# A change to a kernel

A Trainium2 kernel in raw Bass. Each change is traced through the code before it is run; then its result is given, and at the end why.

## The inputs

The reference program's inputs, by name, type and shape:

~~~text
x: float32 [4, 512, 256]
fside_16xSxS_0: float32 [16, 512, 512]
cond_64: float32 [4, 64]
mask_BxS_bk0: bool [4, 512]
mask_BxS_bf1: bool [4, 512]
L0_cond_g_in: float32 [256]
L0_cond_null_attn_bias: float32 [16]
L0_cond_Wq: float32 [256, 1024]
L0_cond_Wkv: float32 [256, 128]
L0_cond_Wo: float32 [1024, 256]
L0_cond_g_out: float32 [256]
L0_ffn_weight: float32 [256, 256]
L1_cond_g_norm: float32 [256]
L1_cond_Wq: float32 [256, 1024]
L1_cond_Wkv: float32 [256, 128]
L1_cond_q_scale: float32 [64]
L1_cond_k_scale: float32 [64]
L1_cond_null_attn_bias: float32 [16]
L1_cond_w0: float32 [1, 256]
L1_cond_b0: float32 [256]
L1_cond_g0: float32 [256]
L1_cond_w1: float32 [256, 256]
L1_cond_b1: float32 [256]
L1_cond_g1: float32 [256]
L1_cond_w2: float32 [256, 16]
L1_cond_b2: float32 [16]
L1_cond_Wout: float32 [1024, 256]
L1_cond_g_out: float32 [256]
L1_ffn_w_router: float32 [256, 8]
L1_ffn_w1: float32 [8, 256, 1024]
L1_ffn_w2: float32 [8, 1024, 256]
L1_ffn_bias: float32 [1, 1, 256]
L2_cond_wt: float32 [8, 256]
L2_cond_wg: float32 [8, 64]
L2_cond_w_gate: float32 [8, 256, 128]
L2_cond_w_up: float32 [8, 256, 128]
L2_cond_w_down: float32 [8, 128, 256]
L2_cond_sw_gate: float32 [256, 256]
L2_cond_sw_up: float32 [256, 256]
L2_cond_sw_down: float32 [256, 256]
L2_ffn_Wr: float32 [256, 8]
L2_ffn_W1: float32 [8, 256, 1024]
L2_ffn_W2: float32 [8, 1024, 256]
L3_cond_g_norm: float32 [256]
L3_cond_Wq: float32 [256, 1024]
L3_cond_Wkv: float32 [256, 128]
L3_cond_q_scale: float32 [64]
L3_cond_k_scale: float32 [64]
L3_cond_null_attn_bias: float32 [16]
L3_cond_w0: float32 [1, 256]
L3_cond_b0: float32 [256]
L3_cond_g0: float32 [256]
L3_cond_w1: float32 [256, 256]
L3_cond_b1: float32 [256]
L3_cond_g1: float32 [256]
L3_cond_w2: float32 [256, 16]
L3_cond_b2: float32 [16]
L3_cond_Wout: float32 [1024, 256]
L3_cond_g_out: float32 [256]
L3_ffn_gate_w: float32 [8, 256]
L3_ffn_w1: float32 [8, 256, 512]
L3_ffn_w2: float32 [8, 512, 256]
L3_ffn_w3: float32 [8, 256, 512]
~~~

## The kernel

This version passes the check below. Parts that the changes do not touch are left out, as marked.

~~~python
from contextlib import ExitStack, contextmanager
import concourse.bass as bass
from concourse import mybir
F32 = mybir.dt.float32
BF16 = mybir.dt.bfloat16
I32 = mybir.dt.int32
U8 = mybir.dt.uint8
ALU = mybir.AluOpType
ACT = mybir.ActivationFunctionType
AX = mybir.AxisListType
ds = bass.ds
P = 128
B, S, D = 4, 512, 256
T = B * S
# ... lines 15 to 17 left out
H, DH = 16, 64
HP = H // 2
E = 8
EPS = 1e-5
NEG = -1e30
REV = 640
class Memory:
    cleared = []
# ... lines 26 to 30 left out
    def release(self):
        for semaphore in Memory.cleared:
# ... lines 33 to 35 left out
        Memory.cleared = self.semaphores
    def sb(self, name, shape, dt=F32):
        return self.stack.enter_context(self.nc.sbuf_tensor(f"{self.prefix}_{name}", shape, dt))
    def ps(self, name, shape, dt=F32):
        return self.stack.enter_context(self.nc.psum_tensor(f"{self.prefix}_{name}", shape, dt))
    def sem(self, name):
        self.semaphores.append(self.nc.alloc_semaphore(name=f"{self.prefix}_{name}"))
        return self.semaphores[-1]
# ... lines 44 to 66 left out
def row(ap_1d, partitions=P):
    n = ap_1d.shape[0]
    return ap_1d.rearrange("(a n) -> a n", a=1).to_broadcast([partitions, n])
def make_constants(nc, c, x):
    with ExitStack() as stack:
        m = Memory(nc, stack, "const")
        filled = m.sem("filled")
        done = m.sem("done")
        block = stack.enter_context(nc.Block())
        @block.sync
        def _(sp):
            sp.dma_start(c.x[:], x.rearrange("b (t p) d -> p (b t) d", p=P)).then_inc(c.x_loaded, 16)
        @block.gpsimd
        def _(pool):
# ... lines 81 to 94 stand in the diff
        J = range(len(layers))
        def each(name, shape, dt=F32):
            return [m.sb(f"{name}{j}", shape, dt) for j in J]
        w0, b0, g0, b1, g1 = (each(n, [P, D]) for n in ("w0", "b0", "g0", "b1", "g1"))
        w1, w2, b2 = each("w1", [P, KD, D]), each("w2", [P, KD, H]), each("b2", [H, 1])
        dist_i, dist = m.sb("dist_i", [P, QT], I32), m.sb("dist", [P, QT])
        hid, act, act_t = each("hid", [P, QT, D]), each("act", [P, QT, D]), each("act_t", [P, KD, S])
        stats, mv = each("stats", [P, QT, 6]), each("mv", [P, QT, 2])
        out_row = each("out_row", [H, REV])
        t_ps = [m.ps(f"t_ps{j}", [P, KD, S]) for j in J]
        h_ps = [m.ps(f"h_ps{j}", [P, QT, D]) for j in J]
        o_ps = [h_ps[j][0:H, 0:S // D, :].rearrange("p t d -> p (t d)") for j in J]
        loaded = [m.sem(f"loaded{j}") for j in J]
        rev_stored = [m.sem(f"rev_stored{j}") for j in J]
        names = "dist_made link mv_ready rooting rstd_ready pre_ready act_ready t_ready t_copied h_ready o_ready row_ready".split()
        (dist_made, link_s, mv_ready, rooting, rstd_ready, pre_ready, act_ready, t_ready, t_copied, h_ready, o_ready, row_ready) = (m.sem(x) for x in names)
# ... lines 111 to 113 left out
        def _(sp):
            for j, (w, _) in enumerate(layers):
                for dst, src in ((w0, w["w0"].rearrange("a n -> (a n)")), (b0, w["b0"]), (g0, w["g0"]), (b1, w["b1"]), (g1, w["g1"])):
                    sp.dma_start(dst[j][:], row(src)).then_inc(loaded[j], 16)
# ... lines 118 to 126 left out
        def _(pool):
            pool.iota(dist_i[:], pattern=[[-P, QT]], base=S - 1, channel_multiplier=-1).then_inc(dist_made, 1)
            for n in range(2):
                for j in J:
                    pool.wait_ge(mv_ready, QT * (N * n + j + 1))
                    inverse_root(pool, c, mv[j][:, :, 1], ALU.add, EPS, rooting, N * n + j + 1, rstd_ready)
        @block.vector
        def _(dve):
            linked = [0]
            def link(ins):
                linked[0] += 1
                ins.then_inc(link_s, 1)
                dve.wait_ge(link_s, linked[0])
            def statistics(j):
                for t in range(QT):
                    nc.vector.bn_stats(stats[j][:, t, :], hid[j][:, t, :]).then_inc(link_s, 1)
                linked[0] += QT
                dve.wait_ge(link_s, linked[0])
                for t in range(QT):
                    nc.vector.bn_aggr(mv[j][:, t, :], stats[j][:, t, :]).then_inc(mv_ready, 1)
            def normalise(n, j, g):
                dve.wait_ge(rstd_ready, N * n + j + 1)
                for t in range(QT):
                    nc.vector.tensor_scalar(hid[j][:, t, :], hid[j][:, t, :], mv[j][:, t, 0:1], mv[j][:, t, 1:2],
                                            ALU.subtract, ALU.mult).then_inc(link_s, 1)
                linked[0] += QT
                dve.wait_ge(link_s, linked[0])
                nc.vector.tensor_tensor(hid[j][:], hid[j][:], g[:].unsqueeze(1).to_broadcast([P, QT, D]), ALU.mult).then_inc(pre_ready, 1)
# ... lines 155 to 160 left out
            for j in J:
                nc.vector.memset(out_row[j][:, S:REV], NEG).then_inc(row_ready, 1)
            for j in J:
                dve.wait_ge(loaded[j], 16 * 8)
                for t in range(QT):
                    nc.vector.scalar_tensor_tensor(out=hid[j][:, t, :], in0=w0[j][:], scalar=dist[:, t:t + 1], in1=b0[j][:],
                                                   op0=ALU.mult, op1=ALU.add).then_inc(link_s, 1)
                linked[0] += QT
                dve.wait_ge(link_s, linked[0])
# ... lines 170 to 174 left out
            for j in J:
                dve.wait_ge(h_ready, j + 1)
                dve.wait_ge(act_ready, j + 1)
                link(nc.vector.tensor_tensor(hid[j][:], h_ps[j][:], b1[j][:].unsqueeze(1).to_broadcast([P, QT, D]), ALU.add))
# ... lines 179 to 183 left out
            for j in J:
                dve.wait_ge(o_ready, j + 1)
                nc.vector.tensor_scalar(out_row[j][:, 0:S], o_ps[j], b2[j][:, 0:1], None, ALU.add).then_inc(row_ready, 1)
# ... lines 187 to 218 left out
NULLS = 2 * DH + H
def attention_inputs(nc, c, l, w, cond, mask, stack, block):
    cosine = l != 0
# ... lines 222 to 224 left out
    wq = m.sb("wq", [P, KD, H * DH])
    mask_w = m.sb("mask_w", [P, T // 4], mybir.dt.uint32)
    mask_u = mask_w[:].bitcast(U8)
    null_bias = m.sb("null_bias", [P, H])
    null_k, nsq, nn = m.sb("null_k", [P, DH]), m.sb("nsq", [P, DH]), m.sb("nn", [P, 1])
    qs, ks = m.sb("qs", [P, DH]), m.sb("ks", [P, DH])
    stats, mv = m.sb("stats", [P, B, QT, 6]), m.sb("mv", [P, B, QT, 2])
    xn = c.h
    kf, ksq, kn = m.sb("kf", [P, B, QT, DH]), m.sb("ksq", [P, QT, DH]), m.sb("kn", [P, B, QT])
    kdup = [m.sb(f"kdup{n}", [P, QT, 2, DH]) for n in range(2)]
    sq = [m.sb(f"sq{n}", [P, H, DH]) for n in range(2)]
    q_sb = [m.sb(f"q_sb{n}", [P, H, DH]) for n in range(4)] if cosine else None
    qn = m.sb("qn", [P, NT, H])
# ... lines 238 to 250 stand in the diff
        sp.dma_start(g[:], w["g"].rearrange("(k p) -> p k", p=P)).then_inc(loaded, 16)
        sp.dma_start(null_k[:], row(cond[0:1, :].rearrange("a d -> (a d)"))).then_inc(loaded, 16)
        if cosine:
            sp.dma_start(qs[:], row(w["q_scale"])).then_inc(loaded, 16)
# ... lines 255 to 268 stand in the diff
        if cosine:
            pool.wait_ge(null_summed, 1)
            inverse_root(pool, c, nn[:], ALU.max, 1e-24, null_floored, 1, null_root)
        pool.wait_ge(loaded, 16 * n_loads)
        for b in range(B):
            if cosine:
                for j in range(QT):
                    t = QT * b + j
                    pool.wait_ge(q_summed, t + 1)
                    inverse_root(pool, c, qn[:, t, :], ALU.max, 1e-24, q_floored, t + 1, q_root)
                    if j == 1:
                        pool.wait_ge(k_summed, b + 1)
                        inverse_root(pool, c, kn[:, b, :], ALU.max, 1e-24, k_floored, b + 1, k_root)
                    pool.wait_ge(q_root, t + 1)
                    pool.wait_ge(kv_read, 3 * (b + 1))
                    pool.tensor_tensor(nulls_of(b, j), nulls_of(b, j), qn[:, t, :], ALU.mult).then_inc(nsn_scaled, 1)
                    pool.wait_ge(nsn_scaled, t + 1)
                    pool.tensor_tensor(nulls_of(b, j), nulls_of(b, j), null_bias[:], ALU.subtract).then_inc(nsn_ready, 1)
            else:
                pool.wait_ge(kv_read, 3 * (b + 1))
                for j in range(QT):
                    pool.tensor_tensor(nulls_of(b, j), nulls_of(b, j), null_bias[:], ALU.subtract).then_inc(nsn_ready, 1)
        pool.wait_ge(nsn_ready, NT)
    @block.vector
    def _(dve):
        linked = [0]
        def link(ins):
            linked[0] += 1
            ins.then_inc(link_s, 1)
            dve.wait_ge(link_s, linked[0])
        def null_and_mask():
            dve.wait_ge(loaded, 16 * n_loads)
            if cosine:
                nc.vector.tensor_tensor(nsq[:], null_k[:], null_k[:], ALU.mult).then_inc(link_s, 1)
                nc.vector.scalar_tensor_tensor(out=ks[:], in0=qs[:], scalar=8.0, in1=ks[:], op0=ALU.mult, op1=ALU.mult).then_inc(link_s, 1)
# ... lines 304 to 314 stand in the diff
            flat = wq[:].rearrange("p k (h d) -> p (k h) d", d=DH)
            pair = null_k[:].unsqueeze(1).to_broadcast([P, H, DH])
            for k in range(KD):
                link(nc.vector.scalar_tensor_tensor(out=sq[k][:], in0=flat[:, H * k:H * (k + 1), :], scalar=-1.0 if cosine else -DH ** -0.5, in1=pair,
                                                    op0=ALU.mult, op1=ALU.mult))
                nc.vector.tensor_reduce(wkv[:, k, 2 * DH:], sq[k][:], AX.X, ALU.add).then_inc(wn_ready, 1)
        def statistics(b):
            if l == 0:
                dve.wait_ge(c.x_loaded, 16)
            for t in range(QT):
                nc.vector.bn_stats(stats[:, b, t, :], c.x[:, QT * b + t, :]).then_inc(link_s, 1)
            linked[0] += QT
            dve.wait_ge(link_s, linked[0])
            for t in range(QT):
                nc.vector.bn_aggr(mv[:, b, t, :], stats[:, b, t, :]).then_inc(mv_ready, 1)
        def normalise(b):
            dve.wait_ge(rstd_ready, b + 1)
            for t in range(QT):
                nc.vector.tensor_scalar(xn[:, QT * b + t, :], c.x[:, QT * b + t, :], mv[:, b, t, 0:1], mv[:, b, t, 1:2],
                                        ALU.subtract, ALU.mult).then_inc(xn_ready, 1)
        def square_keys(b):
            dve.wait_ge(kv_read, 3 * (b + 1))
            link(nc.vector.tensor_tensor(ksq[:], kf[:, b, :, :], kf[:, b, :, :], ALU.mult))
            nc.vector.tensor_reduce(kn[:, b, :], ksq[:], AX.X, ALU.add).then_inc(k_summed, 1)
            dve.wait_ge(k_summed, b + 1)
        def keys(b):
            dve.wait_ge(kv_read, 3 * (b + 1))
            if cosine:
                dve.wait_ge(k_root, b + 1)
                link(nc.vector.tensor_tensor(kf[:, b, :, :], kf[:, b, :, :], kn[:, b, :].unsqueeze(2).to_broadcast([P, QT, DH]), ALU.mult))
            if b >= 2:
                dve.wait_ge(kt_ready, b - 1)
            for n in range(2):
                if cosine:
                    nc.vector.tensor_tensor(kdup[b % 2][:, :, n, :], kf[:, b, :, :], ks[:].unsqueeze(1).to_broadcast([P, QT, DH]), ALU.mult).then_inc(kdup_ready, 1)
                else:
                    nc.vector.tensor_scalar(kdup[b % 2][:, :, n, :], kf[:, b, :, :], DH ** -0.5, None, ALU.mult).then_inc(kdup_ready, 1)
        def sum_q(t):
            dve.wait_ge(q_squared, t + 1)
            nc.vector.tensor_reduce(qn[:, t, :], sq[t % 2][:], AX.X, ALU.add).then_inc(q_summed, 1)
        def keep_q(t):
            dve.wait_ge(q_copied, t + 1)
            dve.wait_ge(q_root, t + 1)
            nc.vector.tensor_tensor(q_sb[t % 4][:], q_sb[t % 4][:], qn[:, t, :].unsqueeze(2).to_broadcast([P, H, DH]), ALU.mult).then_inc(q_kept, 1)
        def take_qt(n):
            b, i = wide_q[n]
            dve.wait_ge(q_ready, n + 1)
            nc.vector.tensor_copy(c.qt[:, i, S * b:S * (b + 1)], q_ps[n // 2 % 2][:, n % 2, :]).then_inc(qt_copied_v, 1)
# ... lines 363 to 369 left out
        for b in range(B):
            if cosine:
# ... lines 372 to 395 left out
    def _(a):
        def take_xt(b):
            a.wait_ge(xt_ready, b + 1)
            for k in range(KD):
                nc.scalar.activation(c.xt[:, k, S * b:S * (b + 1)], x_ps[:, k, :], ACT.Copy, scale=g[:, k:k + 1]).then_inc(xt_copied, 1)
        def take_kv(b):
            a.wait_ge(kv_ready, b + 1)
            kv = x_ps[:].rearrange("p k s -> p (k s)").rearrange("p (k s) -> p k s", k=KD)[:, :, 0:2 * NULLS].rearrange("p k (t n) -> p k t n", n=NULLS)
            nc.scalar.activation(kf[:, b, :, :].rearrange("p (k t) d -> p k t d", k=KD), kv[:, :, :, 0:DH], ACT.Copy).then_inc(kv_read, 1)
            nc.scalar.activation(c.v[:, QT * b:QT * (b + 1), :].rearrange("p (k t) d -> p k t d", k=KD), kv[:, :, :, DH:2 * DH], ACT.Copy).then_inc(kv_read, 1)
            nc.scalar.activation(c.nsn[:, b, :, :].rearrange("p (k t) d -> p k t d", k=KD), kv[:, :, :, 2 * DH:], ACT.Copy).then_inc(kv_read, 1)
        def take_kt(b):
            a.wait_ge(kt_ready, b + 1)
            nc.scalar.activation(c.kt[:, b, :], x_ps[:, 0, :], ACT.Copy).then_inc(kt_copied, 1)
        def take_q(t):
# ... lines 411 to 417 left out
            else:
                a.wait_ge(wn_ready, KD)
            nc.scalar.activation(sq[t % 2][:].rearrange("p h d -> p (h d)"), flat, ACT.Square).then_inc(q_squared, 1)
        def turned_q(t):
            a.wait_ge(qt_ready, t + 1)
            nc.scalar.activation(c.qt[:, :, P * t:P * (t + 1)], qt_ps[:], ACT.Copy).then_inc(qt_copied_a, 1)
        def take_qt(n):
            b, i = wide_q[n]
            a.wait_ge(q_ready, n + 1)
            nc.scalar.activation(c.qt[:, i, S * b:S * (b + 1)], q_ps[n // 2 % 2][:, n % 2, :], ACT.Copy).then_inc(qt_copied_a, 1)
        a.wait_ge(loaded, 16 * n_loads)
# ... lines 429 to 456 left out
        a.wait_ge(kt_copied, B)
    @block.tensor
    def _(pe):
        def turn_x(b):
            pe.wait_ge(xn_ready, QT * (b + 1))
            if b:
                pe.wait_ge(kv_read, 3 * b)
# ... lines 464 to 466 left out
            last.then_inc(xt_ready, 1)
        def project_kv(b):
            pe.wait_ge(wn_ready, KD)
            if b:
                pe.wait_ge(kt_copied, b)
            for t in range(QT):
                tok = slice(S * b + t * P, S * b + (t + 1) * P)
                for k in range(KD):
                    last = nc.tensor.matmul(x_ps[:, t // 2, NULLS * (t % 2):NULLS * (t % 2 + 1)], c.xt[:, k, tok], wkv[:, k, :], start=(k == 0), stop=(k == KD - 1))
            last.then_inc(kv_ready, 1)
        def turn_k(b):
            pe.wait_ge(kdup_ready, 2 * (b + 1))
            pe.wait_ge(kv_read, 3 * (b + 1))
            if b + 1 < B:
                pe.wait_ge(xt_copied, KD * (b + 2))
            for t in range(QT):
                last = nc.tensor.transpose(x_ps[:, 0, t * P:(t + 1) * P], kdup[b % 2][:, t, :, :].rearrange("p n d -> p (n d)"), c.ident[:])
            last.then_inc(kt_ready, 1)
        def project_q(t):
# ... lines 486 to 488 left out
            for n in range(2):
                for k in range(KD):
                    last = nc.tensor.matmul(q_ps[t % 2][:, n, :], c.xt[:, k, P * t:P * (t + 1)], wq[:, k, S * n:S * (n + 1)], start=(k == 0), stop=(k == KD - 1))
# ... lines 492 to 499 left out
        def project_qt(n):
# ... lines 501 to 503 left out
            for k in range(KD):
                last = nc.tensor.matmul(q_ps[n // 2 % 2][:, n % 2, :], wq[:, k, P * i:P * (i + 1)], c.xt[:, k, S * b:S * (b + 1)], start=(k == 0), stop=(k == KD - 1))
            last.then_inc(q_ready, 1)
        pe.wait_ge(loaded, 16 * n_loads)
        turn_x(0)
        for b in range(B):
            pe.wait_ge(xt_copied, KD * (b + 1))
            if cosine:
# ... lines 512 to 531 left out
        if cosine:
            for t in (NT - 2, NT - 1):
                turn_q(t)
def rounds(engine, n, one):
    one(0, True, False)
    with engine.Fori(1, n - 1) as i:
        one(i, False, False)
    one(n - 1, False, True)
def counted(engine, value):
    return value if isinstance(value, int) else engine.to_reg(value)
def attention(nc, c, l, bias_of, causal_select):
    cosine = l != 0
    ORDER = (0, 3, 1, 2)
# ... lines 545 to 550 stand in the diff
            bias = [[m.sb(f"bias{n}{hh}", [P, S]) for hh in range(2)] for n in range(2)]
        else:
# ... lines 553 to 558 stand in the diff
        rb_sb = m.sb("rb_sb", [P, B, P])
        s_ps = [m.ps(f"s_ps{n}", [P, S]) for n in range(3)]
# ... lines 561 to 569 stand in the diff
        steps = [(i, q, b) for i in range(HP) for q in ORDER for b in range(B)]
        def bias_ap(i, q, hh):
            return bias[i % 2][hh][:, P * (QT - 1 - q):S] if cosine else bias[i % 2][hh][q][:]
        def turn_of(p):
            return p + max(0, (p - 2) // B)
        def turn_of_sums(G):
            return min((B + 1) * G + B + 2, NP + G)
        def turned_tile(e, blocks):
            return t_ps[e % 2][:, :, 0:blocks, :].rearrange("p n c s -> p c n s")
        def pt_and_turned(p):
            blocks = 2 * (steps[p][1] + 1)
            return pt[p % 4][:, 0:P * blocks].rearrange("p (c n s) -> p c n s", n=2, s=DH), turned_tile(turn_of(p), blocks)
        def group_ap(tile, G):
            i, q, _ = steps[B * G]
            return tile[:, :, q, 2 * i:2 * i + 2]
        def taken_by_vector(p):
            return steps[p][1] == 0 or p % 2 == 1
        @block.sync
        def _(sp):
            if cosine:
                sp.wait_ge(c.bands_stored, 32)
            for i in range(HP):
                if i >= 2:
                    sp.wait_ge(s_read, 2 * ROUND * (i - 1))
                if cosine:
                    for hh in range(2):
                        sp.dma_start(bias[i % 2][hh][:], bias_of(i, hh)).then_inc(bias_loaded[i % 2][0], 16)
                else:
                    for q in ORDER:
                        for hh in range(2):
                            sp.dma_start(bias[i % 2][hh][q][:], bias_of(i, hh, q)).then_inc(bias_loaded[i % 2][q], 16)
        @block.gpsimd
        def _(pool):
            def select(i, q):
                if causal_select:
                    pool.wait_ge(bias_loaded[i % 2][q], 32 * (i // 2 + 1))
                    for hh in range(2):
# ... lines 607 to 623 stand in the diff
                pool.tensor_copy(rexp[:], group_ap(rinv, G).unsqueeze(3).to_broadcast([P, B, 2, DH])).then_inc(rexp_ready, 1)
                pool.tensor_tensor(group_ap(c.p_null, G), group_ap(c.p_null, G), group_ap(rinv, G), ALU.mult).then_inc(null_out, 1)
            pool.wait_ge(null_out, NG)
        @block.vector
        def _(dve):
            def largest(p):
                i, q, b = steps[p]
                n = P * (q + 1)
                if p % B == 0:
                    if causal_select:
                        dve.wait_ge(bias_ready, 2 * (p // B + 1))
                    elif p % ROUND == 0:
                        dve.wait_ge(bias_loaded[i % 2][0], 32 * (i // 2 + 1))
                for hh in range(2):
                    h = 2 * i + hh
# ... lines 639 to 645 stand in the diff
                dve.wait_ge(turned, 2 * (e + 1))
                if p >= 4:
                    dve.wait_ge(pv_done, p - 3)
                nc.vector.tensor_copy(*pt_and_turned(p)).then_inc(t_copied[e % 2], 1)
            def invert(G):
                dve.wait_ge(sum_ready, G + 1)
                nc.vector.reciprocal(group_ap(rinv, G), group_ap(rsum, G)).then_inc(rinv_ready, 1)
            def put_out(G):
                i, q, _ = steps[B * G]
                e = turn_of_sums(G)
                dve.wait_ge(t_copied[e % 2], e // 2 + 1)
                dve.wait_ge(pv_done, B * (G + 1))
                nc.vector.tensor_tensor(c.out_t[:, i, :].rearrange("p (b q s) -> p b q s", b=B, q=QT)[:, :, q, :],
                                        o_ps[:], rb_sb[:], ALU.mult).then_inc(out_ready, 1)
            largest(0)
            for p in range(NP + B + 1):
                if p + 1 < NP:
# ... lines 663 to 665 left out
                if 2 <= p < NP + 2 and taken_by_vector(p - 2):
# ... lines 667 to 669 left out
            dve.wait_ge(out_ready, NG)
        @block.scalar
        def _(a):
            def exponentials(p):
                i, q, b = steps[p]
                n = P * (q + 1)
                for hh in range(2):
                    h = 2 * i + hh
                    a.wait_ge(s_read, 2 * p + hh + 1)
                    if p >= 4 and hh == 0:
                        a.wait_ge(turned, 2 * (turn_of(p - 4) + 1))
                    nc.scalar.activation(pr[p % 4][:, hh, 0:n], sc[p % 4][:, hh, 0:n], ACT.Exp, scale=-1.0, bias=nmax[:, b, q, h:h + 1],
                                         accum_out=rsum[:, b, q, h:h + 1]).then_inc(p_ready, 1)
            def null_keys(G):
                a.wait_ge(null_less, G + 1)
                nc.scalar.activation(group_ap(c.p_null, G), group_ap(c.p_null, G), ACT.Exp).then_inc(null_ready, 1)
            def take_pt(p):
                e = turn_of(p)
                a.wait_ge(turned, 2 * (e + 1))
                if p >= 4:
                    a.wait_ge(pv_done, p - 3)
                nc.scalar.activation(*pt_and_turned(p), ACT.Copy).then_inc(t_copied[e % 2], 1)
            def take_rb(G):
                e = turn_of_sums(G)
                a.wait_ge(turned, 2 * (e + 1))
# ... lines 695 to 697 left out
            for p in range(NP + 4):
                if p < NP:
                    exponentials(p)
                if p < NP and p % B == B - 1:
                    null_keys(p // B)
                if 2 <= p < NP + 2 and not taken_by_vector(p - 2):
                    take_pt(p - 2)
                if p % B == 3 and p > B:
                    take_rb(p // B - 1)
        @block.tensor
        def _(pe):
            def scores(p):
                i, q, b = steps[p]
                n = P * (q + 1)
                tok = slice(S * b + P * q, S * b + P * (q + 1))
                for hh in range(2):
                    d = slice(DH * hh, DH * (hh + 1))
# ... lines 715 to 725 stand in the diff
                if e >= 2:
                    pe.wait_ge(t_copied[e % 2], e // 2)
                for hh in range(2):
                    pe.wait_ge(p_ready, 2 * p + hh + 1)
                    for kb in range(q + 1):
                        for n in range(2):
                            d = slice(DH * n, DH * (n + 1))
                            last = nc.tensor.transpose(t_ps[e % 2][:, n, (q + 1) * hh + kb, :], pr[p % 4][d, hh, P * kb:P * (kb + 1)], c.ident[d, d])
                            if hh == 1 and kb == q:
                                last.then_inc(turned, 1)
            def turn_sums(G):
                e = turn_of_sums(G)
                pe.wait_ge(t_copied[e % 2], e // 2)
                pe.wait_ge(rexp_ready, G + 1)
                for b in range(B):
                    for n in range(2):
                        d = slice(DH * n, DH * (n + 1))
                        last = nc.tensor.transpose(t_ps[e % 2][:, n, b, :], rexp[d, b, :, :].rearrange("p n d -> p (n d)"), c.ident[d, d])
                        if b == B - 1:
                            last.then_inc(turned, 1)
            def values(p):
                _, q, b = steps[p]
# ... lines 748 to 751 left out
                for kb in range(q + 1):
                    for hh in range(2):
                        last = nc.tensor.matmul(o_ps[DH * hh:DH * (hh + 1), p % B, :], c.v[:, QT * b + kb, :],
                                                pt[p % 4][:, P * ((q + 1) * hh + kb):P * ((q + 1) * hh + kb + 1)], start=(kb == 0), stop=(kb == q))
                last.then_inc(pv_done, 1)
            scores(0)
            scores(1)
            for p in range(NP + 4):
                if p + 2 < NP:
                    scores(p + 2)
                if 1 <= p <= NP:
# ... lines 763 to 767 left out
def attention_output(nc, c, l, w_out, g_out, cond, later, stack, block):
# ... lines 769 to 774 left out
    pn_t = m.sb("pn_t", [H, 2, S])
# ... lines 776 to 778 left out
    two_banks = m.ps("two_banks", [P, KD, S])
    pn_ps, nw_ps = two_banks[:, 0, :], two_banks[:, 1, 0:D]
    loaded, cleared, cols_ready, nw_ready, nw_copied = (m.sem(x) for x in ("loaded", "cleared", "cols_ready", "nw_ready", "nw_copied"))
    pn_ready, pn_copied, y_ready, yn_ready, h_ready, link_s = (m.sem(x) for x in ("pn_ready", "pn_copied", "y_ready", "yn_ready", "h_ready", "link"))
    mv_ready, rooting, rstd_ready = m.sem("mv_ready"), m.sem("rooting"), m.sem("rstd_ready")
    @block.sync
    def _(sp):
        sp.dma_start(wo[:], w_out.rearrange("(c p) n -> p c n", p=P)).then_inc(loaded, 16)
        sp.dma_start(g[:], row(g_out)).then_inc(loaded, 16)
        for n in range(2):
            sp.dma_start(null_v[DH * n:DH * (n + 1), :], cond[1:2, :].rearrange("a d -> d a")).then_inc(loaded, 16)
# ... lines 790 to 792 left out
    def _(pool):
        pool.memset(null_cols[:], 0.0).then_inc(cleared, 1)
        pool.wait_ge(loaded, 64)
        for b in range(B):
# ... lines 797 to 799 left out
            pool.tensor_tensor(c.h[:, QT * b:QT * (b + 1), :], yn[:, b % 2, :, :], g[:].unsqueeze(1).to_broadcast([P, QT, D]),
                               ALU.mult).then_inc(h_ready, 1)
# ... lines 802 to 812 left out
    def _(dve):
        linked = [0]
        def link(ins):
            linked[0] += 1
            ins.then_inc(link_s, 1)
            dve.wait_ge(link_s, linked[0])
        dve.wait_ge(loaded, 64)
        dve.wait_ge(cleared, 1)
        flat = null_cols[:].rearrange("p c h -> p (c h)")
        for n in range(2):
            rows = slice(DH * n, DH * (n + 1))
            nc.vector.tensor_copy(flat[rows, n:n + (H + 2) * (HP - 1) + 1:H + 2], null_v[rows, :].to_broadcast([DH, HP])).then_inc(cols_ready, 1)
        for b in range(B):
            dve.wait_ge(y_ready, b + 1)
            for t in range(QT):
                nc.vector.bn_stats(stats[:, t, :], y_ps[b % 2][:, t, :]).then_inc(link_s, 1)
            linked[0] += QT
            dve.wait_ge(link_s, linked[0])
# ... lines 831 to 835 left out
            for t in range(QT):
                nc.vector.tensor_scalar(yn[:, b % 2, t, :], y_ps[b % 2][:, t, :], mv[:, t, 0:1], mv[:, t, 1:2],
                                        ALU.subtract, ALU.mult).then_inc(yn_ready, 1)
# ... lines 839 to 863 left out
class TernaryLinear:
    def __init__(self, nc, c, weight, stack):
# ... lines 866 to 870 left out
        self.s_ps = m.ps("s_ps", [P, 1])
        names = "loaded part_ready sum_ready w_ready wt_ready wt_copied ht_ready ht_copied y_ready x_ready link".split()
        (self.loaded, self.part_ready, self.sum_ready, self.w_ready, self.wt_ready, self.wt_copied, self.ht_ready, self.ht_copied,
         self.y_ready, self.x_ready, self.link_s) = (m.sem(x) for x in names)
    def prepare(self, block):
        nc, c, w, part, scale = self.nc, self.c, self.w, self.part, self.scale
        ROUND = 12582912.0
# ... lines 878 to 881 left out
        def _(dve):
            linked = [0]
            def link(ins):
                linked[0] += 1
                ins.then_inc(self.link_s, 1)
                dve.wait_ge(self.link_s, linked[0])
            dve.wait_ge(self.loaded, 16)
            nc.vector.tensor_reduce(part[:], w[:], AX.XY, ALU.add, apply_absolute_value=True).then_inc(self.part_ready, 1)
            dve.wait_ge(self.sum_ready, 1)
            link(nc.vector.tensor_scalar(scale[:], self.s_ps[:], 1.0 / (D * D), EPS, ALU.mult, ALU.max))
            link(nc.vector.reciprocal(part[:], scale[:]))
            link(nc.vector.tensor_scalar(w[:], w[:], part[:, 0:1], ROUND, ALU.mult, ALU.add))
            link(nc.vector.tensor_scalar(w[:], w[:], ROUND, -1.0, ALU.subtract, ALU.max))
            nc.vector.tensor_scalar(w[:], w[:], 1.0, None, ALU.min).then_inc(self.w_ready, 1)
        @block.tensor
        def _(pe):
            pe.wait_ge(self.part_ready, 1)
            nc.tensor.matmul(self.s_ps[:], c.ones_f[:], part[:], start=True, stop=True).then_inc(self.sum_ready, 1)
    def apply(self, block, h_ready, h_ps, y_ps, y_read):
        nc, c, w, w_t, h_t = self.nc, self.c, self.w, self.w_t, self.h_t
        @block.vector
        def _(dve):
            for b in range(B):
                dve.wait_ge(self.y_ready, b + 1)
                nc.vector.scalar_tensor_tensor(out=c.x[:, QT * b:QT * (b + 1), :], in0=y_ps[b % 2][:], scalar=self.scale[:, 0:1],
                                               in1=c.x[:, QT * b:QT * (b + 1), :], op0=ALU.mult, op1=ALU.add).then_inc(self.x_ready, 1)
# ... lines 908 to 936 left out
                if b < 2:
                    pe.wait_ge(y_read, QT * (B - 1 + b))
                else:
                    pe.wait_ge(self.x_ready, b - 1)
                for t in range(QT):
                    for k in range(KD):
                        last = nc.tensor.matmul(y_ps[b % 2][:, t, :], h_t[:, b % 2, k, P * t:P * (t + 1)], w_t[:, k, :],
                                                start=(k == 0), stop=(k == KD - 1))
                last.then_inc(self.y_ready, 1)
class Shared:
    pass
def shared(nc, stack):
    c = Shared()
# ... lines 950 to 955 stand in the diff
    c.x_loaded, c.bands_stored, c.rows_cleared = m.sem("x_loaded"), m.sem("bands_stored"), m.sem("rows_cleared")
    return c
def attention_memory(nc, stack, c, l):
    m = Memory(nc, stack, f"mem{l}")
    c.kt = m.sb("kt", [P, B, S])
    c.v = m.sb("v", [P, NT, DH])
    c.kmask = m.sb("kmask", [P, B, S], BF16)
    c.nsn, c.p_null = m.sb("nsn", [P, B, QT, H]), m.sb("p_null", [P, B, QT, H])
    c.qt = m.sb("qt", [P, HP, T])
    c.out_t = c.qt
def band_bias(band):
    def bias_of(i, hh):
        return band[i * 2 + hh, :, :]
# ... lines 969 to 975 left out
def route(nc, c, mx, src, w_router, sorted_rows, r, ahead, stack, block, after=None, beside=None, cond=None, w_cond=None):
# ... lines 977 to 979 left out
    g_t, wg_t = m.sb("g_t", [DH, B]), m.sb("wg_t", [DH, E])
# ... lines 981 to 986 left out
    base_i, base = m.sb("base_i", [P, E], I32), m.sb("base", [P, E])
# ... lines 988 to 994 left out
    x_ps = [m.ps(f"x_ps{n}", [P, S]) for n in range(2)]
    l_ps, r_ps = m.ps("l_ps", [P, NT, E]), m.ps("r_ps", [P, NT + 1, E])
    w_ps = r_ps[:, 0:KD, :]
    names = "loaded iota_ready iota_f wt_ready wr_ready xt_ready xt_copied logits_ready lg_ready exp_ready sel_ready rank_ready pos_ready link".split()
    (loaded, iota_ready, iota_f, wt_ready, wr_ready, xt_ready, xt_copied, logits_ready, lg_ready, exp_ready, sel_ready, rank_ready,
     pos_ready, link_s) = (m.sem(x) for x in names)
    scattered, scattered_0 = m.pool_dma_sem("scattered", NT * mx.top)
    n_loads = 3 if cond is not None else 1
# ... lines 1003 to 1014 left out
    def _(pool):
        pool.iota(desc_i[:], pattern=[[-1, E]], base=E, channel_multiplier=0).then_inc(iota_ready, 1)
        pool.iota(base_i[:], pattern=[[mx.cap, E]], base=0, channel_multiplier=0).then_inc(iota_ready, 1)
        pool.iota(edge_i[:], pattern=[[P, NT]], base=0, channel_multiplier=0).then_inc(iota_ready, 1)
        pool.iota(tile_i[:], pattern=[[1, mx.tiles]], base=0, channel_multiplier=0).then_inc(iota_ready, 1)
# ... lines 1020 to 1031 left out
    def _(a):
# ... lines 1033 to 1035 left out
        for b in range(B):
            for k in range(KD):
                a.wait_ge(xt_ready, KD * b + k + 1)
                nc.scalar.activation(c.xt[:, k, S * b:S * (b + 1)], x_ps[k][:], ACT.Copy).then_inc(xt_copied, 1)
# ... lines 1040 to 1044 left out
    def _(pe):
        if mx.by_rows:
            pe.wait_ge(loaded, 16 * n_loads)
# ... lines 1048 to 1050 left out
        for b in range(B + 1):
            if b < B:
                if after is not None:
                    pe.wait_ge(after[0], after[1] * QT * (b + 1))
                for k in range(KD):
                    if b >= 1:
                        pe.wait_ge(xt_copied, KD * (b - 1) + k + 1)
                    for t in range(QT):
                        last = nc.tensor.transpose(x_ps[k][:, P * t:P * (t + 1)], src[:, QT * b + t, P * k:P * (k + 1)], c.ident[:])
                    last.then_inc(xt_ready, 1)
            if b >= 1:
                pe.wait_ge(xt_copied, KD * b)
                if b == 1:
                    pe.wait_ge(loaded, 16 * n_loads)
# ... lines 1065 to 1081 left out
    def _(dve):
        linked = [0]
        V = nc.vector
        def link(ins):
            linked[0] += 1
            ins.then_inc(link_s, 1)
            dve.wait_ge(link_s, linked[0])
# ... lines 1089 to 1106 left out
        if mx.top == 2:
            V.tensor_tensor(sel[:, 0:NT, :], hot[0][:], hot[1][:], ALU.add).then_inc(sel_ready, 1)
# ... lines 1109 to 1155 left out
class CapacityWeights:
    def __init__(self, nc, stack, mx, w1, w2):
# ... lines 1158 to 1160 left out
        self.w1_loaded, self.w2_loaded = ([m.sem(f"{x}_loaded{n}") for n in range(2)] for x in ("w1", "w2"))
# ... lines 1162 to 1165 left out
def experts_by_capacity(nc, c, mx, cw, sorted_rows, expert_rows, r, func, bias=None):
# ... lines 1167 to 1169 left out
    with ExitStack() as stack:
# ... lines 1171 to 1178 left out
        xs_loaded = [m.sem(f"xs_loaded{n}") for n in range(2)]
        bias_sb = m.sb("bias", [P, D]) if bias is not None else None
        names = "xt_ready xt_copied h_ready hid_ready y_ready y_copied bias_loaded prepared".split()
        (xt_ready, xt_copied, h_ready, hid_ready, y_ready, y_copied, bias_loaded, prepared) = (m.sem(x) for x in names)
# ... lines 1183 to 1186 left out
        YT = max(CT // 2, 1)
# ... lines 1188 to 1190 left out
        def _(sp):
# ... lines 1192 to 1195 left out
            if bias is not None:
                sp.dma_start(bias_sb[:], row(bias.rearrange("a b d -> (a b d)"))).then_inc(bias_loaded, 16)
            with sp.Fori(0, R - 1) as i:
                for n in range(2):
                    done = sp.to_reg(i * (2 * YT) + YT * (n + 1) + 1)
                    sp.wait_ge(y_ready, 1)
                    sp.wait_ge(y_ready, done)
# ... lines 1203 to 1207 left out
        def _(pool):
            for rows in r.rows:
                pool.memset(rows[:], 0.0).then_inc(prepared, 1)
            if bias is not None:
                pool.wait_ge(bias_loaded, 16)
                pool.tensor_tensor(c.x[:], c.x[:], bias_sb[:].unsqueeze(1).to_broadcast([P, NT, D]), ALU.add).then_inc(prepared, 1)
            if r.rows:
                pool.wait_ge(prepared, len(r.rows) + (bias is not None))
            with pool.Fori(0, R) as i:
                for n in range(2):
                    done = pool.to_reg(i * (2 * YT) + YT * (n + 1) + 1)
                    pool.wait_ge(y_copied, 1)
                    pool.wait_ge(y_copied, done)
# ... lines 1221 to 1224 left out
        def _(pe):
            def turn(i, n):
                pe.wait_ge(xs_loaded[n], i * 16 + 16)
                for k in range(KD):
                    pe.wait_ge(xt_copied, i * (2 * KD) + KD * n + 1)
                    for t in range(CT):
                        last = nc.tensor.transpose(x_ps[k][:, P * t:P * (t + 1)], xs[n][:, t, P * k:P * (k + 1)], c.ident[:])
                    last.then_inc(xt_ready, 1)
            def first_products(i, n):
                pe.wait_ge(w1_loaded[n], i * 16 + 16)
                pe.wait_ge(xt_copied, i * (2 * KD) + KD * (n + 1) + 1)
# ... lines 1236 to 1266 left out
        def _(dve):
            def take_x(i, n):
                for k in range(KD):
                    dve.wait_ge(xt_ready, i * (2 * KD) + KD * n + k + 1)
                    dve.wait_ge(h_ready, i * (2 * FC) + 1)
                    nc.vector.tensor_copy(xs_t[n][:, k, :], x_ps[k][:, 0:cap]).then_inc(xt_copied, 1)
# ... lines 1273 to 1295 left out
class TileWeights:
    def __init__(self, nc, stack, mx, weights):
# ... lines 1298 to 1302 left out
        self.loaded = m.sem("loaded")
        self.loads = [(t[:], w.rearrange("e (k p) f -> p (e k) f", p=P), self.loaded)
                      for t, w in zip((self.wa, self.wb, self.wd), weights)]
def experts_by_tile(nc, c, mx, tw, sorted_rows, expert_rows, r):
    F = mx.hidden
    FC = F // P
    G = 4
    wa, wb, wd = tw.wa, tw.wb, tw.wd
    with ExitStack() as stack:
# ... lines 1312 to 1324 left out
        xs_loaded = [m.sem(f"xs_loaded{n}") for n in range(G)]
# ... lines 1326 to 1328 left out
        (xt_ready, xt_copied, ab_ready, act_ready, lin_ready, hid_ready, ht_ready, ht_copied, y_ready, y_copied) = (m.sem(x) for x in names)
# ... lines 1330 to 1333 left out
        def _(sp):
# ... lines 1335 to 1338 left out
            with sp.Fori(0, R - 1) as i:
                for n in range(G):
                    turned = sp.to_reg(i * G + n + 1)
                    sp.wait_ge(xt_ready, 1)
                    sp.wait_ge(xt_ready, turned)
                    load(i * G + G + n, n)
        @block.gpsimd
        def _(pool):
            with pool.Fori(0, R) as i:
                for n in range(G):
                    done = pool.to_reg(i * G + n + 1)
                    pool.wait_ge(y_copied, 1)
                    pool.wait_ge(y_copied, done)
# ... lines 1352 to 1355 left out
        def _(pe):
            def expert_of(t):
                return pe.value_load(r.owner[0:1, ds(t, 1)], min_val=0, max_val=E - 1)
            def turn_x(i, n, first):
# ... lines 1360 to 1362 left out
                last.then_inc(xt_ready, 1)
            def first_products(i, n, first, expert):
                pe.wait_ge(xt_copied, i * G + n + 1)
# ... lines 1366 to 1421 left out
        def _(dve):
            def take_x(i, n, first):
                dve.wait_ge(xt_ready, i * G + n + 1)
                if not (first and n < 2):
                    dve.wait_ge(ab_ready, i * G + n - 1)
                nc.vector.tensor_copy(xs_t[n % 2][:], x_ps[:]).then_inc(xt_copied, 1)
            def one(i, first, last):
                for n in range(G):
                    if n + 1 < G or not last:
                        take_x(i, n + 1, first)
                    if n < G:
# ... lines 1433 to 1441 left out
                        nc.vector.tensor_tensor(hid[n % 2][:], (lin if mx.gate else act)[n % 2][:], b_ps[n % 2][:, 0:F], ALU.mult).then_inc(hid_ready, 1)
            take_x(0, 0, True)
            rounds(dve, R, one)
def combine(nc, c, mx, expert_rows, r, start, dst, stack, block, rows=None):
# ... lines 1446 to 1448 left out
    cleared, added = m.sem("cleared"), m.sem("added")
    G = 4
    got = [m.pool_dma_sem(f"got{g}", G * mx.top) for g in range(NT // G)]
    @block.gpsimd
    def _(pool):
        if clear:
            pool.memset(rows[0][:, 0:NT // 2, :], 0.0).then_inc(cleared, 1)
            pool.wait_ge(cleared, 2)
# ... lines 1457 to 1461 left out
    def _(dve):
        if clear:
            nc.vector.memset(rows[0][:, NT // 2:, :], 0.0).then_inc(cleared, 1)
        for t in range(NT):
            if t % G == 0:
                dve.wait_ge(got[t // G][0], got[t // G][1] + 16 * G * mx.top)
            for k in range(mx.top):
                nc.vector.scalar_tensor_tensor(out=dst[:, t, :], in0=rows[k][:, t, :], scalar=r.weight[k][:, t:t + 1],
                                               in1=(start if k == 0 else dst)[:, t, :], op0=ALU.mult,
                                               op1=ALU.add).then_inc(added, 1)
                dve.wait_ge(added, mx.top * t + k + 1)
    return added, mx.top
class SharedExpert:
    def __init__(self, nc, c, w_gate, w_up, w_down, stack):
# ... lines 1476 to 1484 left out
        (self.loaded, self.gu_ready, self.act_ready, self.lin_ready, self.hid_ready, self.ht_ready, self.ht_copied, self.y_ready,
         self.h_ready) = (m.sem(x) for x in names)
# ... lines 1487 to 1572 left out
def build(nc, d, out):
# ... lines 1574 to 1583 left out
    Memory.cleared, Memory.pool_dma_semaphores = [], {}
    with ExitStack() as stack:
# ... lines 1586 to 1588 left out
        done = scratch("expert", [max(mx.rows for mx in mixtures.values()), D])
# ... lines 1590 to 1595 left out
        def attend(l, w, mask, bias_of, causal, w_out, later=(), beside=None, ternary=None):
# ... lines 1597 to 1678 left out
~~~

## The check

Each version is built for the chip and then run in the instruction-level simulator with its race detector on. The run must end, and the outputs must be finite and agree with the reference within bounds. A version can fail by a data race, a semaphore race, a deadlock, NaN or inf, wrong values, a read of memory that it has not written, or a refusal by the build. The simulator fills memory that was never written with NaN and refuses most reads of bytes that still belong to an earlier tile. The race detector takes semaphore waits and drains, with what follows from them, as order. Queue order serves between TensorE's matmuls and transposes, except in the row-tile case below; on another engine it does not order a compute instruction's write after an earlier compute instruction's read, whatever the distance. It also counts as data races, when nothing orders them, two engines on one PSUM bank and 32-partition quadrant, reads included; two matmuls from different row tiles of one tiling mode into one bank and quadrant; and two Pool instructions in which different Q7 cores both read or both write the same 16 partitions, the cores being counted from each operand's start partition. A wait on an engine's compute instruction covers its earlier compute instructions. Most reads of SBUF or PSUM bytes last written under another tensor's name are refused, padding included.

## Change 1, to the kernel above

~~~diff
--- before.py
+++ after.py
@@ -81,14 +81,16 @@
             pool.memset(c.ident[:], 0.0).then_inc(filled, 1)
             pool.memset(c.before[:], 1.0).then_inc(filled, 1)
             pool.memset(c.ones_b[:], 1.0).then_inc(done, 1)
+            pool.memset(c.lead[:], 0.0).then_inc(filled, 1)
             pool.memset(c.ones_f[:], 1.0).then_inc(done, 1)
             pool.memset(c.minus_half[:], -0.5).then_inc(done, 1)
-            pool.wait_ge(filled, 2)
+            pool.wait_ge(filled, 3)
+            pool.memset(c.lead[DH:DH + 1, :], 1.0).then_inc(done, 1)
             pool.affine_select(out=c.ident[:], in_=c.ident[:], compare_op=ALU.not_equal, fill=1.0, base=0,
                                pattern=[[-1, P]], channel_multiplier=1).then_inc(done, 1)
             pool.affine_select(out=c.before[:], in_=c.before[:], compare_op=ALU.is_gt, fill=0.0, base=0,
                                pattern=[[1, P]], channel_multiplier=-1).then_inc(done, 1)
-            pool.wait_ge(done, 5)
+            pool.wait_ge(done, 6)
 def relative_bias(nc, c, layers):
     with ExitStack() as stack:
         m = Memory(nc, stack, "rel")
@@ -238,13 +240,13 @@
     x_ps = m.ps("x_ps", [P, KD, S])
     q_ps = [m.ps(f"q_ps{n}", [P, 2, S]) for n in range(2)]
     qt_ps = m.ps("qt_ps", [P, HP, P])
-    names = "loaded cleared link xn_ready xt_ready xt_copied kv_ready kv_read kdup_ready kt_ready kt_copied wn_ready".split()
-    (loaded, cleared, link_s, xn_ready, xt_ready, xt_copied, kv_ready, kv_read, kdup_ready, kt_ready, kt_copied, wn_ready) = (m.sem(s) for s in names)
+    names = "loaded link xn_ready xt_ready xt_copied kv_ready kv_read kdup_ready kt_ready kt_copied wn_ready".split()
+    (loaded, link_s, xn_ready, xt_ready, xt_copied, kv_ready, kv_read, kdup_ready, kt_ready, kt_copied, wn_ready) = (m.sem(s) for s in names)
     names = "mv_ready rooting rstd_ready null_summed null_floored null_root k_summed k_floored k_root q_summed q_floored q_root".split()
     (mv_ready, rooting, rstd_ready, null_summed, null_floored, null_root, k_summed, k_floored, k_root, q_summed, q_floored, q_root) = (m.sem(s) for s in names)
     names = "q_ready q_copied q_squared q_kept qt_ready qt_copied_a qt_copied_v nsn_scaled nsn_ready".split()
     (q_ready, q_copied, q_squared, q_kept, qt_ready, qt_copied_a, qt_copied_v, nsn_scaled, nsn_ready) = (m.sem(s) for s in names)
-    n_loads = 7 + (2 if cosine else 0)
+    n_loads = 6 + (2 if cosine else 0)
     wide_q = [(b, i) for b in range(B) for i in range(HP)]
     @block.sync
     def _(sp):
@@ -255,14 +257,12 @@
             sp.dma_start(ks[:], row(w["k_scale"])).then_inc(loaded, 16)
         sp.dma_start(wkv[:, :, 0:2 * DH], w["Wkv"].rearrange("(k p) n -> p k n", p=P)).then_inc(loaded, 16)
         sp.dma_start(wq[:], w["Wq"].rearrange("(k p) n -> p k n", p=P)).then_inc(loaded, 16)
-        for n in range(2):
-            sp.dma_start(mask_w[DH * n:DH * n + 1, :], mask.rearrange("b s -> (b s)").rearrange("(a n) -> a n", a=1)).then_inc(loaded, 16)
+        sp.dma_start(mask_w[:], row(mask.rearrange("b s -> (b s)"))).then_inc(loaded, 16)
         sp.dma_start(null_bias[:], row(w["null_attn_bias"])).then_inc(loaded, 16)
     def nulls_of(b, n):
         return c.nsn[:, b, n, :]
     @block.gpsimd
     def _(pool):
-        pool.memset(c.kmask[:], 0.0).then_inc(cleared, 1)
         for b in range(B):
             pool.wait_ge(mv_ready, QT * (b + 1))
             inverse_root(pool, c, mv[:, b, :, 1], ALU.add, EPS, rooting, b + 1, rstd_ready)
@@ -304,11 +304,7 @@
                 linked[0] += 2
                 dve.wait_ge(link_s, linked[0])
                 nc.vector.tensor_reduce(nn[:], nsq[:], AX.X, ALU.add).then_inc(null_summed, 1)
-            dve.wait_ge(cleared, 1)
-            for n in range(2):
-                at = slice(DH * n, DH * n + 1)
-                link(nc.vector.tensor_scalar(c.kmask[at, :, :], mask_u[at, :].rearrange("a (b s) -> a b s", b=B), 1.0, -NEG,
-                                             ALU.subtract, ALU.mult))
+            link(nc.vector.tensor_scalar(c.kmask[:], mask_u.rearrange("p (b s) -> p b s", b=B), 1.0, -NEG, ALU.subtract, ALU.mult))
             if cosine:
                 dve.wait_ge(null_root, 1)
                 link(nc.vector.scalar_tensor_tensor(out=null_k[:], in0=null_k[:], scalar=nn[:, 0:1], in1=ks[:], op0=ALU.mult, op1=ALU.mult))
@@ -545,6 +541,7 @@
     NG = HP * QT
     NP = NG * B
     ROUND = QT * B
+    BM = 6
     with ExitStack() as stack:
         m = Memory(nc, stack, f"att{l}")
         if cosine:
@@ -553,6 +550,7 @@
             bias = [[[m.sb(f"bias{n}{hh}{q}", [P, P * (q + 1)]) for q in range(QT)] for hh in range(2)] for n in range(2)]
         sc = [c.h[:, QT * n:QT * (n + 1), :].rearrange("p t d -> p (t d)").rearrange("p (h s) -> p h s", h=2) for n in range(4)]
         pr = [m.sb(f"pr{n}", [P, 2, S]) for n in range(4)]
+        bm = [m.sb(f"bm{n}", [P, S]) for n in range(BM)]
         pt = [m.sb(f"pt{n}", [P, 2 * S]) for n in range(4)]
         nmax, rsum, rinv = (m.sb(x, [P, B, QT, H]) for x in ("nmax", "rsum", "rinv"))
         rexp = m.sb("rexp", [P, B, 2, DH])
@@ -561,9 +559,9 @@
         t_ps = [m.ps(f"t_ps{n}", [P, 2, 2 * QT, DH]) for n in range(2)]
         o_ps = m.ps("o_ps", [P, B, P])
         bias_loaded = [[m.sem(f"bias_loaded{n}{q}") for q in range(1 if cosine else QT)] for n in range(2)]
-        names = ("bias_ready s_ready s_read p_ready turned pv_done null_less null_ready sum_ready rinv_ready rexp_ready "
+        names = ("bias_ready masked s_ready s_read p_ready turned pv_done null_less null_ready sum_ready rinv_ready rexp_ready "
                  "out_ready null_out").split()
-        (bias_ready, s_ready, s_read, p_ready, turned, pv_done, null_less, null_ready, sum_ready, rinv_ready, rexp_ready,
+        (bias_ready, masked, s_ready, s_read, p_ready, turned, pv_done, null_less, null_ready, sum_ready, rinv_ready, rexp_ready,
          out_ready, null_out) = (m.sem(x) for x in names)
         t_copied = [m.sem(f"t_copied{n}") for n in range(2)]
         block = stack.enter_context(nc.Block())
@@ -607,17 +605,34 @@
                         diag = bias[i % 2][hh][q][:, P * q:P * (q + 1)]
                         pool.affine_select(out=diag, in_=diag, compare_op=ALU.is_ge, fill=NEG, base=0,
                                            pattern=[[-1, P]], channel_multiplier=1).then_inc(bias_ready, 1)
-            for q in ORDER[0:2]:
+            def mask_bias(p):
+                i, q, b = steps[p]
+                n = P * (q + 1)
+                if p % B == 0:
+                    if causal_select:
+                        pool.wait_ge(bias_ready, 2 * (p // B + 1))
+                    elif p % ROUND == 0:
+                        pool.wait_ge(bias_loaded[i % 2][0], 32 * (i // 2 + 1))
+                if p >= BM:
+                    pool.wait_ge(s_read, 2 * (p - BM) + 1)
+                pool.tensor_tensor(bm[p % BM][:, 0:n], bias_ap(i, q, 0), c.kmask[:, b, 0:n], ALU.add).then_inc(masked, 1)
+            for q in ORDER[0:3]:
                 select(0, q)
+            for p in range(BM):
+                mask_bias(p)
             for G in range(NG):
-                if G + 2 < NG:
-                    i, q, _ = steps[B * (G + 2)]
+                if G + 3 < NG:
+                    i, q, _ = steps[B * (G + 3)]
                     select(i, q)
                 pool.wait_ge(s_read, 2 * B * (G + 1))
                 pool.tensor_tensor(group_ap(c.p_null, G), group_ap(nmax, G), group_ap(c.nsn, G), ALU.subtract).then_inc(null_less, 1)
+                for p in range(B * G + BM, min(B * G + BM + 2, NP)):
+                    mask_bias(p)
                 pool.wait_ge(null_ready, G + 1)
                 pool.wait_ge(p_ready, 2 * B * (G + 1))
                 pool.tensor_tensor(group_ap(rsum, G), group_ap(rsum, G), group_ap(c.p_null, G), ALU.add).then_inc(sum_ready, 1)
+                for p in range(B * G + BM + 2, min(B * G + BM + 4, NP)):
+                    mask_bias(p)
                 pool.wait_ge(rinv_ready, G + 1)
                 if G:
                     pool.wait_ge(turned, 2 * (turn_of_sums(G - 1) + 1))
@@ -639,7 +654,9 @@
                     dve.wait_ge(s_ready, 2 * p + hh + 1)
                     if p >= 4:
                         dve.wait_ge(p_ready, 2 * (p - 4) + hh + 1)
-                    nc.vector.tensor_tensor_reduce(sc[p % 4][:, hh, 0:n], s_ps[(2 * p + hh) % 3][:, 0:n], bias_ap(i, q, hh), -1.0, c.nsn[:, b, q, h:h + 1],
+                    if hh == 0:
+                        dve.wait_ge(masked, p + 1)
+                    nc.vector.tensor_tensor_reduce(sc[p % 4][:, hh, 0:n], s_ps[(2 * p + hh) % 3][:, 0:n], bias_ap(i, q, 1) if hh else bm[p % BM][:, 0:n], -1.0, c.nsn[:, b, q, h:h + 1],
                                                    ALU.add, ALU.min, nmax[:, b, q, h:h + 1]).then_inc(s_read, 1)
             def take_pt(p):
                 e = turn_of(p)
@@ -715,11 +732,9 @@
                     k = 2 * p + hh
                     if k >= 3:
                         pe.wait_ge(s_read, k - 2)
-                    nc.tensor.matmul(s_ps[k % 3][:, 0:n], c.ones_b[d, :], c.kmask[d, b, 0:n], start=True, stop=False)
-                for hh in range(2):
-                    d = slice(DH * hh, DH * (hh + 1))
-                    k = 2 * p + hh
-                    nc.tensor.matmul(s_ps[k % 3][:, 0:n], c.qt[d, i, tok], c.kt[d, b, 0:n], start=False, stop=True).then_inc(s_ready, 1)
+                    if hh:
+                        nc.tensor.matmul(s_ps[k % 3][:, 0:n], c.lead[d, :], c.kmask[d, b, 0:n], start=True, stop=False)
+                    nc.tensor.matmul(s_ps[k % 3][:, 0:n], c.qt[d, i, tok], c.kt[d, b, 0:n], start=(hh == 0), stop=True).then_inc(s_ready, 1)
             def turn(p):
                 q = steps[p][1]
                 e = turn_of(p)
@@ -950,6 +965,7 @@
     m = Memory(nc, stack, "all")
     c.ident, c.ones_f, c.minus_half = m.sb("ident", [P, P]), m.sb("ones_f", [P, P]), m.sb("minus_half", [P, 1])
     c.before, c.ones_b = m.sb("before", [P, P], BF16), m.sb("ones_b", [P, P], BF16)
+    c.lead = m.sb("lead", [P, P], BF16)
     c.x, c.h = m.sb("x", [P, NT, D]), m.sb("h", [P, NT, D])
     c.xt = m.sb("xt", [P, KD, T])
     c.zero = m.sb("zero", [P, D])
~~~

### Trace

1. Hunks in order.
- a. Constants: new Pool memsets of `c.lead` (0.0, then 1.0 on partition 64); waits become `filled` 3, `done` 6.
- b. Semaphore `cleared` is removed; `n_loads` drops by one.
- c. Two one-partition mask DMAs become one broadcast DMA into all of `mask_w`; the Pool memset of `c.kmask` goes.
- d. One VectorE `tensor_scalar` writes `c.kmask` on 128 partitions.
- e. `BM = 6`, six tiles `bm` of [P, S] fp32, semaphore `masked`.
- f. Pool: `mask_bias(p)` reads `bias_ap(i, q, 0)` and `c.kmask`, writes `bm[p % 6]`; `select` runs three groups ahead, not two.
- g. VectorE `largest`: for hh = 0 it waits on `masked` and reads `bm`.
- h. TensorE `scores`: mask matmul only for hh = 1, with `c.lead`; banks `s_ps[k % 3]`.
- i. `c.lead`, [P, P] bf16.

2. Constants. `filled` gets ident, before, lead: 3, the full count, so the 1.0 write follows the 0.0 write. `done` gets ones_b, ones_f, minus_half, lead row, two selects: 6. The write starts at partition 64, a quadrant start, on another tensor than its neighbours. Both counts agree.

3. Loads. g, null_k, wkv, wq, mask, null_bias make 6, plus qs and ks make 8 for cosine. `16 * n_loads` is the full total. `row` needs a 1-D operand, and `mask.rearrange("b s -> (b s)")` gives one; the removed lines put the same row into one partition of `mask_w`, so the length fits. Only the source repeats.

4. Removed waits: only `dve.wait_ge(cleared, 1)`, whose memset is gone too. `null_and_mask` begins with the wait on `loaded`. The new instruction writes all of `c.kmask` under that name: 0 for mask 1, -1e30 for mask 0. It is wrapped in `link`. The block end before `attention` is left out.

5. Values. For hh = 1, d = 64:128; `c.lead[d, :]` is 1.0 in its first row and 0 elsewhere, so the product is one row of `c.kmask`, and 0 times -1e30 is finite. For hh = 0, `bm` = bias + kmask, at worst -2e30, finite in fp32; `start=(hh == 0)` opens the group. Each group has exactly one start. The sum matches the earlier one.

6. Banks. Do two row tiles meet in one bank? k = 2p uses rows 0:64, k = 2p+1 rows 64:128, in different banks mod 3. Bank reuse by k after k-3 changes row tile, and `pe.wait_ge(s_read, k - 2)` still precedes the first matmul of k: read k-3 is done, and it waited on `s_ready` for k-3. `s_ready` increments stay in k order.

7. Ring `bm`. NG = 32, NP = 128. The prologue does p = 0..5; G = 0 does 6, 7, then 8, 9; G = 15 does 66..69; G = 30 does 126, 127; G = 31 none. Each p appears once in order, so `masked` ≥ p+1 names step p. The overwrite waits `s_read` ≥ 2(p-6)+1: for p = 6 that is 1, the hh = 0 read of step 0, slot 0; for p = 127 it is 243, step 121, slot 1. That closes write-after-read.

8. Does `bias_ready` keep its meaning? Selects come as groups 0, 1, 2, then G+3 up to 31, two increments each, so 2(g+1) still names group g. `mask_bias` at trip G reaches p = 4G+9, group G+2, selected at trip G-1 or in the prologue. The wait at p % 4 == 0 precedes all four steps of the group, and it orders the Pool read after the Pool select.

9. Deadlock through the earlier select? `select(G+3)` blocks Pool on `bias_loaded`. For i ≥ 2 the load needs `s_read` ≥ 32(i-1). First case: group 8 (i = 2) is selected at G = 5 and needs `s_read` ≥ 32, steps 0..15. Before trip 5 Pool has masked up to p = 25 and has itself waited `s_read` ≥ 40 at trip 4. Last case: group 28 (i = 7) at G = 25 needs 192; trip 24 waited 200. No cycle.

10. Cosine layers: does `mask_bias` block on a load? At p = 32 (trip 6, second half, 32 = 24+8) it waits `bias_loaded[0][0]` ≥ 64, whose DMAs need `s_read` ≥ 32; Pool has seen 56. At p = 112 (trip 26): 192 needed, 216 seen. Two DMAs per round give 32 each, a full count.

11. Deadlock through `masked`? VectorE's `largest(p+1)` runs in trip p; the order of `invert` and `put_out` in that loop is left out. Pool at trip G waits `s_read` ≥ 8(G+1), steps up to 4G+3, masked already up to 4G+5. It then masks 4G+6, 4G+7, needing `s_read` 8G+1, 8G+3, already met. The waits on `null_ready` and `p_ready` need ScalarE through `null_keys(G)` at p = 4G+3, before which its `turned` waits and copies concern steps up to 4G and `take_rb(G-2)`, which needs `rexp_ready` from trip G-2. Then 4G+8, 4G+9 are masked before `rinv_ready` ≥ G+1. So, as far as `masked` goes, VectorE can issue through `largest(4G+9)` before `invert(G)` must have run. ScalarE takes `take_rb(G)` at p = 4G+7, and `turn_of_sums(G)` = 5G+6 falls between the turns of steps 4G+5 and 4G+6, so `invert(G)` already had to come earlier than that in the flow: `largest(4G+10)` waits `p_ready` for step 4G+6, and `largest(4G+14)` needs a turn beyond the sums. That bounds `invert(G)` only before `largest(4G+14)`; its exact place is not printed, and the printed lines show no cycle.

12. Is Pool's new read of `bias` ordered before the reload? The DMA for round i waits `s_read` ≥ 32(i-1), covering VectorE's last read of round i-2, step 16(i-1)-1, which waited `masked` ≥ 16(i-1). That covers all Pool reads of that round transitively.

13. Pool neighbours. `mask_bias` sits unwaited beside selects and the `p_null`, `rsum` instructions. All operands start at partition 0 and span 128, so each Q7 core keeps its own 16 partitions, as the Trainium skill, GPSIMD Engine Reference, describes. `select(G+3)` writes group G+3's tiles while earlier masks read groups up to G+1: for G+3 in round i the tile `bias[i % 2][hh][q]` differs in q or parity, and its previous readers precede the reload. All operands are SBUF; the mixed fp32 and bf16 inputs are not one 32-bit integer case, and the Trainium skill does not say more on mixed dtypes.

14. Space. Growth is 12 KiB plus 256 bytes per partition. Printed, layer 0 in `attention`: x, h, xt 16 KiB each = 48; kt 8, v 4, kmask 4, nsn and p_null 2, qt 64 = 82; bias 4 × 1280 × 4 bytes = 20; pr 16, pt 16, bm 12; three statistics 3, rexp 2, rb_sb 2; constants about 3. That is about 204 KiB. In bytes: constants 512+512+32+256×3+1024 = 2848; 49152; 83968; 20480; 45056; 7168; total 208672. The Trainium skill, SBUF — State Buffer, gives about 208 KiB usable: about 4,200 bytes spare. Cosine layers use 8 KiB of bias, 12 KiB less. Allocations in lines 1574 to 1678 are left out, so the full total cannot be formed.

15. Weighing. No printed line gives a race, a miscount or a cycle. The riskiest new access is Pool's read of `bias` against the reload, closed by `dve.wait_ge(masked, p + 1)` together with `sp.wait_ge(s_read, 2 * ROUND * (i - 1))`. The printed space fits narrowly; unseen tensors could cause a refusal. The forecast is a pass.

Verdict before the run: it passes the check (chance of passing: 66 in 100).

### Result

The version failed with a data race.

~~~text
RaceCondition: Serialization hazard (Pool instruction with Q7 core 4 writing SBUF partitions 64-79 then Pool instruction with Q7 core 0 writing SBUF partitions 64-79): the earlier instruction is Pool instruction #10 and engine Pool is only synchronized with Pool instructions through #8 when the current instruction issues; two Q7 cores both reading, or both writing, the same 16 SBUF partitions at the same time can corrupt data and hang the Pool engine (seen on trn2 hardware). Make the Pool engine wait for the earlier instruction's completion before it issues the current one.
Earlier instruction:
I-60 :  PL Memset out=[dt.float32@all_minus_half_set:[[1, 128], [1, 1]]] mode=Const constant=3204448256  update:S[const_done]++1
Current instruction:
I-62 :  PL Memset wait:S[const_filled]>=3 out=[dt.bfloat16@all_lead_set+8192:[[128, 1], [1, 128]]] mode=Const constant=16256  update:S[const_done]++1
~~~

## Trying a fix

The message pairs the `c.minus_half` memset, instruction #10, with the 1.0 write to `c.lead[DH:DH + 1, :]`. Counted from start partition 0, core 4 writes partitions 64-79 in the first; counted from start partition 64, core 0 serves them in the second. `filled` at 3 orders Pool only through #8, the `c.lead` zero memset; the `ones_f` memset and #10 follow it. Step 2 checked counts, not cores. The changed line also has the mirror fault: both `affine_select` calls follow unwaited, and their core 4 writes 64-79 again. A repair that keeps the row write on Pool with start partition 64 must separate it on both sides. Placing it last does so with one added wait: `done` at 5 covers ones_b, ones_f, minus_half and both selects, and `done` at 6 covers the row.

~~~diff
--- before.py
+++ after.py
@@ -86,9 +86,10 @@
             pool.memset(c.minus_half[:], -0.5).then_inc(done, 1)
             pool.wait_ge(filled, 3)
-            pool.memset(c.lead[DH:DH + 1, :], 1.0).then_inc(done, 1)
             pool.affine_select(out=c.ident[:], in_=c.ident[:], compare_op=ALU.not_equal, fill=1.0, base=0,
                                pattern=[[-1, P]], channel_multiplier=1).then_inc(done, 1)
             pool.affine_select(out=c.before[:], in_=c.before[:], compare_op=ALU.is_gt, fill=0.0, base=0,
                                pattern=[[1, P]], channel_multiplier=-1).then_inc(done, 1)
+            pool.wait_ge(done, 5)
+            pool.memset(c.lead[DH:DH + 1, :], 1.0).then_inc(done, 1)
             pool.wait_ge(done, 6)
 def relative_bias(nc, c, layers):
~~~

All earlier Pool instructions of the block are complete before the row write, and the final wait holds back later Pool work, so cores 0 and 4 no longer meet on partitions 64-79. Five increments precede the first wait and the sixth is issued after it, so no count can stall. No memory is added. The risk left is a fault in `attention` that the early stop hid, chiefly the VectorE order in left-out lines. A pass is likely. Chance of passing: 85 in 100.

The patched version passed the check.

The run confirms that the hazard is gone and that no other fault shows behind it in this check; the patched version was not run on a chip. The patch cures the fault: the row write is ordered on both sides. It gives up its overlap with the two selects. A wait on `done` at 3 before the write in its old place, and at 4 after it, would likely serve too. No run tested either side alone.

## Why change 1 failed

The deciding rule comes from the check: Q7 cores are counted from each operand's start partition, and two cores may not both read, or both write, the same 16 partitions unordered, whichever tensors they belong to. Before the change every printed neighbour started at partition 0, so cores and partitions agreed without a wait. The Trainium skill, GPSIMD Engine Reference, states that consecutive Pool instructions are no barrier between cores.

The trace in hindsight. Step 2 drew too much from a sentence that is true in itself: "The write starts at partition 64, a quadrant start, on another tensor than its neighbours." It took different tensors and a quadrant start for safety and checked only the counts. Step 13 ran the core test, but only in `attention`, so step 15 ranked the wrong access as riskiest, and its "No printed line gives a race, a miscount or a cycle." was false.

Step 11's bound is loose. `largest(4G+10)` waits on `masked` for a step that Pool issues in trip G+1, after its wait for `rinv_ready` ≥ G+1, so `invert(G)` must precede `largest(4G+10)`, not only `largest(4G+14)`. The patched version ran to its end, so the left-out order of VectorE makes no cycle there.

To carry over. When a change adds a Pool instruction whose operand starts at a partition other than its neighbours', count the Q7 cores from each start partition, and check that a wait separates it from the Pool instructions before and after it in which a different core reads the same 16 partitions that it reads, or writes the same 16 partitions that it writes, even on other tensors.
